# A change to a kernel

A Trainium2 kernel in raw Bass. Each change is traced through the code before it is run; then its result is given, and at the end why.

## The inputs

From the reference program:

~~~python
kernel_name = 'mk_gnn_resnorm_d4_gnn_r8_2c6a7d'
~~~

The reference program's inputs, by name, type and shape:

~~~text
x: float32 [12500, 32]
src: int32 [400000]
dst: int32 [400000]
edge_attr_2: float32 [400000, 2]
edge_attr_3: float32 [400000, 3]
edge_attr_5: float32 [400000, 5]
edge_weight: float32 [400000]
edge_weight1: float32 [400000, 1]
L0_gnn_W: float32 [6, 8, 8]
L1_gnn_weight: float32 [4, 4, 32, 32]
L2_gnn_g: float32 [32, 96]
L2_gnn_mu: float32 [3, 2]
L2_gnn_sigma: float32 [3, 2]
L2_gnn_root: float32 [32, 32]
L2_gnn_bias: float32 [32]
L3_gnn_w1: float32 [1, 64]
L3_gnn_b1: float32 [64]
L3_gnn_w2: float32 [64, 384]
L3_gnn_b2: float32 [384]
~~~

## The kernel

This version passes the check below. Parts that the changes do not touch are left out, as marked.

~~~python
import concourse.bass as bass
from concourse import mybir
from contextlib import ExitStack
import math
F32 = mybir.dt.float32
I32 = mybir.dt.int32
U32 = mybir.dt.uint32
BF16 = mybir.dt.bfloat16
ALU = mybir.AluOpType
ACT = mybir.ActivationFunctionType
AX = mybir.AxisListType
N, E = 12500, 400000
P = 128
TP = E // P
NP, NJ = 125, 100
T = 25
BODY = 5
# ... lines 18 to 40 left out
def nth4(i, k):
    return i + 1 + k // 4
def nth2(i, k):
    return 2 * i + k // 2 + 1
class Count:
    def __init__(self, h):
        self.h, self.n, self.i, self.per, self.first = h, 0, None, 0, 0
    def up(self, by=1):
        self.n += by
        return self.h
# ... lines 51 to 53 left out
        self.i, self.per, self.first = i, per, self.n
# ... lines 55 to 57 left out
def gnn_kernel(nc, x, src, dst, ea2, ea3, ea5, ew, ew1, W0, W1, G2, MU, SG, ROOT, BIAS, w1, b1, w2, b2, out):
    ctx = ExitStack()
    with ctx:
# ... lines 61 to 66 left out
        def sem(name):
            if name not in sems:
                sems[name] = ctx.enter_context(nc.semaphore("m_" + name))
            return sems[name]
        scan_d = dram("scan", [E, 32])
# ... lines 72 to 81 left out
        mask = sb("mask", [P, TP])
        xs = sb("x", [P, NJ * 32])
        agg = sb("agg", [P, NJ * 32])
        ta = sb("ta", [P, NJ * 32])
# ... lines 86 to 116 left out
        class Carve:
            def __init__(self, at=0):
                self.at = at
            def __call__(self, n, dt=F32):
                o = self.at
                self.at += n
                assert self.at <= ARENA, self.at
# ... lines 124 to 127 left out
        dv = Count(sem("dv"))
# ... lines 129 to 132 left out
        mk = {}
        barriers = {}
        def barrier(e, name):
# ... lines 136 to 138 left out
            e.sem_inc(idle2 if name == "sync" else idle, 1)
        def held(e):
            e.sem_inc(idle, 1)
# ... lines 142 to 145 left out
        r3 = lambda a: a[0:NP, :].rearrange("p (j c) -> p j c", c=32)
        bj = lambda a: a[0:NP, :].unsqueeze(2).to_broadcast([NP, NJ, 32])
        C5 = NB // P
        cv = Carve()
# ... lines 150 to 159 left out
        for layer in (0, 2):
            cv = Carve(16000 if layer == 0 else 0)
            S = 512 if layer == 0 else 384
            tb[layer] = (cv(128), [cv(S) for _ in range(2)], [cv(NP) for _ in range(2)])
        cv = Carve()
# ... lines 165 to 178 left out
        iob = iop.unsqueeze(1).to_broadcast([P, 5, 125])
        R5s = psall[:, 0:640].rearrange("p (s b) -> p s b", s=5)[:, :, 0:125]
        cv = Carve(4000)
        swa, swi, spos = cv(TP), cv(TP, I32), cv(TP)
        cv = Carve()
# ... lines 184 to 190 left out
        assert cv.at <= TOP
        hv = hb_.rearrange("p (s b) -> p s b", s=5)
        cv = Carve()
# ... lines 194 to 197 left out
        S1.at = [cv(2 * T) for _ in range(4)]
        S1.si = [cv(32 * (T + 1)) for _ in range(2)]
        S1.so = [cv(32 * (T + 1)) for _ in range(2)]
        S1.siv = [a.rearrange("p (f t) -> p f t", f=32) for a in S1.si]
        S1.sov = [a.rearrange("p (f t) -> p f t", f=32) for a in S1.so]
# ... lines 203 to 211 left out
        assert cv.at <= TOP
        S1.tv = ps[7][:, 0:4 * T]
        S1.cen = ps[7][:, 200:204]
        S1.mr = psall[:, 2048:2048 + 32 * (T + 1)]
        S1.mrv = S1.mr.rearrange("p (f t) -> p f t", f=32)
        QUADS = [(4 * g, 4) for g in range(6)] + [(24, 1)]
# ... lines 218 to 220 left out
        for layer in range(3):
# ... lines 222 to 226 left out
            L.gb = [cv(T * L.CW) for _ in range(3)]
# ... lines 228 to 230 left out
            L.msk = xr if layer == 1 else mask
            L.at = [cv(T * L.AW) for _ in range(3)]
            L.si = [cv(32 * (T + 1)) for _ in range(2)]
            L.so = [cv(32 * (T + 1)) for _ in range(2)]
            L.mr = psall[:, 2048:2048 + 32 * (T + 1)]
            L.row = [cv(32 * T) for _ in range(2)]
            L.siv = [a.rearrange("p (f t) -> p f t", f=32) for a in L.si]
            L.sov = [a.rearrange("p (f t) -> p f t", f=32) for a in L.so]
            L.mrv = L.mr.rearrange("p (f t) -> p f t", f=32)
            L.sit = [a[:, :, 1:T + 1].rearrange("p f t -> p t f") for a in L.siv]
# ... lines 241 to 244 left out
            def ptmp(n, L=L):
                o = L.poff
                L.poff += T * n
                assert L.poff <= 512, L.poff
                return ps[6][:, o:o + T * n].rearrange("p (t c) -> p t c", t=T)
            def tmp(n, L=L):
                o = L.off
                L.off += T * n
                assert L.off <= L.sm.shape[1], L.off
# ... lines 254 to 256 left out
            if layer == 0:
                L.s1x, L.sn, L.Q, L.a0, L.bm = ptmp(5), ptmp(3), ptmp(9), ptmp(1), tmp(1)
                assert cv.at <= TOP, cv.at
            elif layer == 1:
                L.rows = [a.rearrange("p (t c) -> p t c", c=33) for a in L.at]
                L.OH = [cv(T * NJ) for _ in range(2)]
            elif layer == 2:
# ... lines 264 to 266 left out
        cv = Carve()
        L3 = Layer()
        L3.gb = [cv(T * 32).rearrange("p (t c) -> p t c", t=T) for _ in range(4)]
        L3.idx = [cv(T, U32) for _ in range(4)]
        L3.fr = [cv(T * 9) for _ in range(2)]
        L3.HS = [cv(P * T) for _ in range(2)]
        L3.ds = [cv(P * T) for _ in range(2)]
        L3.sif, L3.sof, L3.mrf = ([cv(32 * (T + 1)) for _ in range(2)] for _ in range(3))
        L3.si, L3.so, L3.mr = ([a.rearrange("p (f t) -> p f t", f=32) for a in b] for b in (L3.sif, L3.sof, L3.mrf))
# ... lines 276 to 285 stand in the diff
        def b3(a, n):
            return a.unsqueeze(3).to_broadcast([P, a.shape[1], a.shape[2], n])
        def bm2(a, n):
            return a.unsqueeze(2).to_broadcast([P, a.shape[1], n, a.shape[2]])
        def tt(i, k):
            return i * (T * BODY) + k * T
        def after(e):
            e.wait_ge(dv.h, dv.now())
# ... lines 294 to 314 left out
        def vector_setup(e):
            e.wait_ge(sem("ld_dst"), 16)
            e.tensor_copy(dstf, dsti).then_inc(dv.up(), 1)
            e.memset(mask[:, 0:1], 0.0).then_inc(dv.up(), 1)
            after(e)
            e.tensor_tensor(mask[:, 1:TP], dstf[:, 1:TP], dstf[:, 0:TP - 1], ALU.is_equal).then_inc(dv.up(), 1)
            e.tensor_scalar(q2[:, 0:TP], dstf, dstf[:, 0:1], None, ALU.is_equal).then_inc(dv.up(), 1)
            after(e)
            e.tensor_reduce(fef[:, :], q2[:, 0:TP], AX.X, ALU.add).then_inc(dv.up(), 1)
# ... lines 324 to 340 left out
            e.tensor_tensor(ohh, hhi.unsqueeze(2).to_broadcast([P, C5, 125]), io125[:, :].unsqueeze(1).to_broadcast([P, C5, 125]), ALU.is_equal).then_inc(dv.up(), 1)
            e.tensor_tensor(ohl, hlo.unsqueeze(2).to_broadcast([P, C5, NJ]), io125[:, 0:NJ].unsqueeze(1).to_broadcast([P, C5, NJ]), ALU.is_equal).then_inc(dv.up(), 1)
# ... lines 343 to 363 left out
        def vector_ends(e):
# ... lines 365 to 369 left out
            for j in range(NJ):
# ... lines 371 to 374 left out
                e.tensor_reduce(icf[0:NP, j:j + 1], junk[0:NP, 0:BL], AX.X, ALU.add).then_inc(dv.up(), 1)
# ... lines 376 to 432 left out
        def onehot(e, n, sl):
            return e.tensor_tensor(O[sl], h5[:, :, bass.ds(n, 1)].to_broadcast([P, 5, 125]), iob, ALU.is_equal)
        def vector_starts(e):
            e.tensor_copy(hb_.rearrange("p (s b) -> p s b", s=5), R5s).then_inc(dv.up(), 1)
            after(e)
            e.tensor_reduce(tot, hv.rearrange("p s b -> p b s"), AX.X, ALU.add).then_inc(dv.up(), 1)
# ... lines 439 to 463 left out
            for b in range(0, 125, 25):
                after(e)
                e.tensor_tensor(
                    big.rearrange("p (t b) -> p t b", t=26), cum[0:NP, b:b + 25].unsqueeze(1).to_broadcast([NP, 26, 25]),
                    tid[0:NP].unsqueeze(2).to_broadcast([NP, 26, 25]), ALU.is_le).then_inc(dv.up(), 1)
                after(e)
                e.tensor_reduce(bst[0:NP, 0:26], big.rearrange("p (t b) -> p t b", t=26), AX.X, ALU.add).then_inc(dv.up(), 1)
# ... lines 471 to 493 left out
        def vector_chunk1(e, c, i, k):
            s4, s2 = k % 4, k % 2
            n0 = dv.n
            def up(ins, name=None):
                ins.then_inc(dv.up(), 1)
                if name:
                    ST[name] = dv.n - n0
            def prev():
                e.wait_ge(dv.h, c * PER1 + (mk["base1"] + dv.n - n0))
# ... lines 503 to 511 left out
            def row(q):
# ... lines 513 to 520 left out
            def mix(g):
                t0, n = QUADS[g]
# ... lines 523 to 530 left out
            e.wait_ge(sem(f"at1_{s4}"), nth4(0 if i is None else i, k) * 16)
            e.wait_ge(sem("p1_b"), c * 2 + 2)
            up(e.tensor_tensor(S1.tent.rearrange("p (q m) -> p q m", m=4), S1.at[s4].unsqueeze(2).to_broadcast([P, 2 * T, 4]),
                               S1.cen.unsqueeze(1).to_broadcast([P, 2 * T, 4]), ALU.subtract), "tent")
            up(e.tensor_copy(S1.siv[s2][:, :, 0:1], S1.sov[1 - s2][:, :, T:T + 1]))
            e.wait_ge(sem("p1_si"), c + 5)
            prev()
            up(e.tensor_tensor_scan(S1.so[s2], S1.mr, S1.si[s2], 0.0, ALU.mult, ALU.add), "scan")
            e.wait_ge(sem("p1_b"), c * 2 + 3)
            e.wait_ge(sem("p1_t"), c * 7 + 7)
            prev()
            outer(0, 12, "oA")
            outer(12, T, "oB")
            row(0)
            row(1)
            rank(0)
            row(2)
            e.wait_ge(sem("p1_b"), c * 2 + 4)
            e.wait_ge(sem(f"sc{s4}"), (0 if i is None else i * 400) + (416 if k == 4 else 16))
            mix(0)
            rank(1)
            row(3)
            mix(1)
            rank(2)
            row(4)
# ... lines 556 to 566 left out
            prev()
            up(e.tensor_copy(pq, pi))
            prev()
            up(e.scalar_tensor_tensor(out=pa, in0=pq, scalar=float(NT1), in1=pa, op0=ALU.mult, op1=ALU.add))
            prev()
            up(e.tensor_copy(S1.adr[s4], pa), "adr")
            assert dv.n - n0 == PER1, dv.n - n0
        def vector_spread(e):
            e.memset(S1.mrv[:, :, 0:1], 0.0).then_inc(dv.up(), 1)
            e.tensor_copy(S1.cen, cst[:, 0:4]).then_inc(dv.up(), 1)
            for a in range(2):
                e.memset(S1.so[a], 0.0).then_inc(dv.up(), 1)
# ... lines 579 to 581 left out
            with e.Fori(0, 31) as i:
# ... lines 583 to 585 left out
        def vector_table2(e):
            for j in range(1):
                e.tensor_tensor(
                    xr[0:NP, 0:NJ * 32].rearrange("p (j c) -> p j c", c=32), xs[0:NP, :].rearrange("p (j c) -> p j c", c=32),
                    biasg[0:NP, :].unsqueeze(1).to_broadcast([NP, NJ, 32]), ALU.add).then_inc(dv.up(), 1)
# ... lines 591 to 598 left out
        def vector_layer0(e, L, i, k):
            s, s2 = k % 3, k % 2
# ... lines 601 to 604 left out
            tv = lambda o, w_: L.at[s][:, o * T:(o + w_) * T].rearrange("p (t c) -> p t c", t=T)
            g0 = L.gb[s].rearrange("p (t c) -> p t c", t=T)
            S = L.sit[s2]
# ... lines 608 to 644 left out
            e.tensor_reduce(S[:, :, 8:32], w7.rearrange("p m t c -> p t c m"), AX.X, ALU.add).then_inc(dv.up(), 1)
            e.tensor_reduce(S[:, :, 0:8], w4, AX.X, ALU.add).then_inc(dv.up(), 1)
        def vector_layer1(e, L, i, k):
            s, s2 = k % 3, k % 2
            b_, ago = BEFORE2[k]
            ohv = L.OH[s2].rearrange("p (t c) -> p t c", t=T)
            e.wait_ge(sem(f"ro1_{s}"), nth3(i, k) * 16)
            e.wait_ge(sem("pe_S"), ((i - ago) * 5 + b_ + 1) * 2 + 10)
            e.tensor_tensor(ohv, L.rows[s][:, :, 32:33].to_broadcast([P, T, NJ]), iop[:, 0:NJ].unsqueeze(1).to_broadcast([P, T, NJ]), ALU.is_equal).then_inc(dv.up(), 1)
            mk[1, "g", k] = dv.n
        def vector_directions(e, L, i, k):
            s = k % 3
            Y = L.YS[s].rearrange("p (t c j) -> p t c j", t=T, c=3)
            a3 = L.dirs[s].rearrange("p (t d) -> p t d", d=3)
            n_ = Y[:, :, 0]
# ... lines 660 to 664 left out
            e.tensor_reduce(n2, SQ, AX.X, ALU.add).then_inc(dv.up(), 1)
# ... lines 666 to 670 left out
            e.tensor_tensor(n_[:, :, 0:2], a3[:, :, 1:3], n2.to_broadcast([P, T, 2]), ALU.mult).then_inc(dv.up(), 1)
            e.tensor_tensor(n_[:, :, 2:3], a3[:, :, 0:1], n2, ALU.mult).then_inc(dv.up(), 1)
            mk[2, "Rn", k] = dv.n
            after(e)
            e.tensor_scalar(sg, n_[:, :, 2:3], 0.0, 2.0, ALU.is_ge, ALU.mult).then_inc(dv.up(), 1)
# ... lines 676 to 678 left out
            e.tensor_tensor(rs, sg, n_[:, :, 2:3], ALU.add).then_inc(dv.up(), 1)
            e.tensor_tensor(sx, sg, n_[:, :, 0:1], ALU.mult).then_inc(dv.up(), 1)
# ... lines 681 to 683 left out
            e.tensor_tensor(rxy, n_[:, :, 0:2], rs.to_broadcast([P, T, 2]), ALU.mult).then_inc(dv.up(), 1)
            after(e)
            e.tensor_tensor(fa, rxy, sx.to_broadcast([P, T, 2]), ALU.mult).then_inc(dv.up(), 1)
            e.tensor_tensor(fb, n_[:, :, 0:2], rxy[:, :, 1:2].to_broadcast([P, T, 2]), ALU.mult).then_inc(dv.up(), 1)
# ... lines 688 to 693 left out
            e.tensor_scalar(Y[:, :, 2, 2:3], n_[:, :, 1:2], -1.0, None, ALU.mult).then_inc(dv.up(), 1)
            mk[2, "Y", k] = dv.n
        def vector_layer2(e, L, i, k):
            s, s2 = k % 3, k % 2
            vector_directions(e, L, i, k)
            g0 = L.gb[s].rearrange("p (t c) -> p t c", t=T)
            a2 = L.at[s].rearrange("p (t d) -> p t d", d=2)
# ... lines 701 to 703 left out
            e.tensor_tensor(DV, bm2(a2, 3), mug[:, :].rearrange("p (k d) -> p k d", k=3).unsqueeze(1).to_broadcast([P, T, 3, 2]), ALU.subtract).then_inc(dv.up(), 1)
# ... lines 705 to 707 left out
            e.tensor_tensor(DF, DF, sgg[:, :].unsqueeze(1).to_broadcast([P, T, 6]), ALU.mult).then_inc(dv.up(), 1)
            after(e)
            e.tensor_reduce(GS, DV, AX.X, ALU.add).then_inc(dv.up(), 1)
            mk[2, "gs", k] = dv.n
            wv = L.work.rearrange("p (q c) -> p q c", c=32)
            e.wait_ge(sem("ac_gs"), i * 5 + k + 1)
            e.wait_ge(sem(f"g2_{s}"), nth3(i, k) * 400)
            e.tensor_tensor(
                wv, g0.rearrange("p t (q c) -> p (t q) c", c=32),
                L.GSP.rearrange("p t (q o) -> p (t q) o", o=1).to_broadcast([P, 3 * T, 32]), ALU.mult).then_inc(dv.up(), 1)
# ... lines 718 to 823 stand in the diff
                e.memset(L3.mr[a][:, :, 0:1], 0.0).then_inc(dv.up(), 1)
# ... lines 825 to 841 stand in the diff
            L = layers[layer]
            e.memset(L.mrv[:, :, 0:1], 0.0).then_inc(dv.up(), 1)
            if layer == 1:
                e.tensor_copy(iop, io125[:, :]).then_inc(dv.up(), 1)
            for a in (0, 1):
                e.memset(L.so[a], 0.0).then_inc(dv.up(), 1)
            barrier(e, "vector")
            per = mk[layer, "per"] = 5 * (DV_CHUNK[layer] + 2)
            its = IT1 if layer == 1 else IT
            np_ = L.np_
            with e.Fori(0, its) as i:
                dv.enter(i, per)
                for k in range(BODY):
                    s2 = k % 2
                    vector_body[layer](e, L, i, k)
                    prev = L.sov[(k - 1) % 2] if k else L.sov[(BODY - 1) % 2]
                    after(e)
                    e.tensor_copy(L.siv[s2][0:np_, :, 0:1], prev[0:np_, :, T:T + 1]).then_inc(dv.up(), 1)
# ... lines 860 to 865 left out
                    e.tensor_tensor_scan(L.so[s2][0:np_], L.mr[0:np_], L.si[s2][0:np_], 0.0, ALU.mult, ALU.add).then_inc(dv.up(), 1)
                    mk[layer, "scan", k] = dv.n
            dv.leave(its)
        def vector_ends_of(e, layer):
            barrier(e, "vector")
            if layer != 1:
                so_ = L3.so[0] if layer == 3 else layers[layer].sov[(BODY - 1) % 2]
                e.tensor_copy(tails[:, :].unsqueeze(2), so_[:, :, T:T + 1]).then_inc(dv.up(), 1)
# ... lines 874 to 886 left out
            if layer == 2:
                e.tensor_tensor(r3(agg), r3(agg), bj(rc), ALU.mult).then_inc(dv.up(), 1)
# ... lines 889 to 893 left out
            e.tensor_reduce(mean[0:NP, :], r3(xs), AX.X, ALU.add).then_inc(dv.up(), 1)
# ... lines 895 to 897 left out
            e.tensor_tensor(r3(xs), r3(xs), bj(mean), ALU.subtract).then_inc(dv.up(), 1)
            after(e)
            e.tensor_tensor(ta[0:NP, :], xs[0:NP, :], xs[0:NP, :], ALU.mult).then_inc(dv.up(), 1)
            after(e)
            e.tensor_reduce(var[0:NP, :], r3(ta), AX.X, ALU.add).then_inc(dv.up(), 1)
# ... lines 903 to 908 left out
            e.tensor_tensor(r3(xs), r3(xs), bj(sd), ALU.mult).then_inc(dv.up(), 1)
# ... lines 910 to 949 left out
        def scalar_table(e, layer):
            _, st, xT = tb[layer]
            w = 128 if layer == 0 else 96
            for g in range(25):
# ... lines 954 to 957 left out
                e.activation(xT[s], ps[6 + s][:, 0:NP], ACT.Copy).then_inc(sem(f"t{layer}_xT"), 1)
                for q in range(4):
# ... lines 960 to 963 left out
                    e.activation(st[s][0:NP, w * q:w * q + w], ps[n % 6][0:NP, 0:w], ACT.Copy).then_inc(sem(f"t{layer}_out"), 1)
        def scalar_chunk1(e, c, i, k):
            i_ = 0 if i is None else i
            s4, s2 = k % 4, k % 2
            e.wait_ge(sem(f"sc{s4}"), (0 if i is None else i * 400) + (416 if k == 4 else 16))
            e.activation(S1.pay[s4].rearrange("p (t c) -> p t c", c=33)[:, :, 32:33], lo[:, bass.ds(c * T, T)].unsqueeze(2), ACT.Copy).then_inc(sem("p1_lo"), 1)
            e.wait_ge(sem(f"inj1_{s4}"), nth4(i_, k) * 16)
            e.wait_ge(dv.h, v1(c - 1, "scan"))
            e.activation(S1.siv[s2][:, :, 1:T + 1].rearrange("p f t -> p t f"), S1.inj[s4].rearrange("p (t f) -> p t f", t=T), ACT.Copy)
            e.activation(S1.mrv[:, :, 1:T + 1], mask[:, bass.ds(c * T, T)].unsqueeze(1).to_broadcast([P, 32, T]), ACT.Copy).then_inc(sem("p1_si"), 1)
# ... lines 974 to 977 left out
            for d, o_ in ((1, S1.tv), (0, S1.tu)):
                e.activation(o_.rearrange("p (t m) -> p t m", t=T), te[:, :, d], ACT.Relu, scale=-1.0 / H3C, bias=ones[:, 0:1]).then_inc(sem("p1_b"), 1)
            for g, (t0, n) in enumerate(QUADS):
# ... lines 981 to 983 left out
                e.activation(S1.xT[xb][:, 0:128 * n], ps[6][:, 0:128 * n], ACT.Copy).then_inc(sem("p1_x"), 1)
        def scalar_spread(e):
            e.sem_inc(sem("p1_b"), 2)
            e.sem_inc(sem("p1_si"), 4)
            e.sem_inc(sem("p1_x"), 1)
            barrier(e, "scalar")
            e.wait_ge(sem("ld_wt1"), 64)
            e.activation(S1.wt.rearrange("p (o a) -> p o a", a=4), S1.wl.rearrange("p (a o) -> p o a", a=4), ACT.Copy).then_inc(sem("p1_w"), 1)
            scalar_chunk1(e, 0, None, 0)
            with e.Fori(0, 31) as i:
                for k in range(1, 5):
                    scalar_chunk1(e, i * 4 + k, i, k)
        def scalar_layer1(e, L, i, k):
            s2 = k % 2
            for h_, (ta_, tb_) in enumerate(((0, 16), (16, 25))):
                bk = 2 * s2 + h_
                e.wait_ge(sem("pe_S"), (i * 5 + k) * 2 + h_ + 11)
                e.activation(L.sit[s2][0:NJ, ta_:tb_, :], ps[bk][0:NJ, 0:32 * (tb_ - ta_)].rearrange("p (t c) -> p t c", c=32), ACT.Copy).then_inc(sem("ac_S"), 1)
        def scalar_layer2(e, L, i, k):
# ... lines 1003 to 1006 left out
            e.activation(L.GSP, L.GS, ACT.Exp, scale=-0.5).then_inc(sem("ac_gs"), 1)
        def scalar_hidden3(e, i, k, c):
            s2 = k % 2
            e.wait_ge(sem(f"ds3_{s2}"), nth2(i, k) * 16)
            e.wait_ge(sem("pe_r"), c * 25 + 25)
            e.activation(L3.HS[s2][0:64], L3.ds[s2][0:64], ACT.Relu, scale=w1c[:, 0:1], bias=w1c[:, 1:2]).then_inc(sem("ac_h"), 1)
        def scalar_frames3(e, i, k):
# ... lines 1014 to 1042 stand in the diff
            for a in range(2):
# ... lines 1044 to 1054 stand in the diff
            L = layers[layer]
            barrier(e, "scalar")
            its = IT1 if layer == 1 else IT
            np_ = L.np_
            per = mk[layer, "per"]
            e.sem_inc(sem(f"rowc{layer}"), 2)
            for k in range(2):
                e.sem_inc(sem(f"rowd{layer}_{k}"), 16)
            if layer == 1:
                e.sem_inc(sem("ac_S"), 10)
            with e.Fori(0, its) as i:
                for k in range(BODY):
                    s2 = k % 2
                    e.wait_ge(dv.h, i * per + mk[layer, "scan", k - 1] if k else (i - 1) * per + mk[layer, "scan", BODY - 1])
                    e.activation(L.mrv[:, :, 1:T + 1], L.msk[:, bass.ds(tt(i, k), T)].unsqueeze(1).to_broadcast([P, 32, T]), ACT.Copy).then_inc(sem(f"am{layer}"), 1)
                    if layer == 1:
                        scalar_layer1(e, L, i, k)
                    elif layer == 2:
                        scalar_layer2(e, L, i, k)
                    e.wait_ge(dv.h, i * per + mk[layer, "scan", k])
                    e.wait_ge(sem(f"rowd{layer}_{s2}"), (i * (3 - s2) + k // 2 + 1) * 16)
                    e.activation(L.row[s2][0:np_].rearrange("p (t f) -> p t f", t=T), L.sov[s2][0:np_, :, 1:T + 1].rearrange("p f t -> p t f"), ACT.Copy).then_inc(sem(f"rowc{layer}"), 1)
                    e.wait_ge(sem(f"rowc{layer}"), i * 5 + k + 3)
                    e.dma_start(
                        scan_d[0:np_ * L.tp_, :].rearrange("(p t) f -> p (t f)", p=np_)[:, bass.ds(tt(i, k) * 32, T * 32)], L.row[s2][0:np_]).then_inc(sem(f"rowd{layer}_{s2}"), 16)
            for s2 in range(2):
                e.wait_ge(sem(f"rowd{layer}_{s2}"), (its * (3 - s2) + 1) * 16)
# ... lines 1082 to 1142 left out
        def tensor_chunk1(e, c, k):
            def turn(g):
                t0, n = QUADS[g]
                e.wait_ge(dv.h, v1(c, "oA" if t0 < 12 else "oB"))
                e.wait_ge(sem("p1_x"), c * 7 + (g + 1))
                for t in range(n):
                    m = e.transpose(ps[6][:, 128 * t:128 * t + 128], S1.xb[:, 128 * (t0 + t):128 * (t0 + t) + 128], ident[:, :])
                m.then_inc(sem("p1_t"), 1)
            def weigh(g):
                t0, n = QUADS[g]
# ... lines 1153 to 1177 left out
        def tensor_spread(e):
            e.sem_inc(sem("p1_t"), 7)
            e.sem_inc(sem("p1_y"), 2)
# ... lines 1181 to 1183 left out
            with e.Fori(0, 31) as i:
# ... lines 1185 to 1190 left out
        def tensor_layer1(e, L, i, k):
            s2 = k % 2
            ohv = L.OH[s2].rearrange("p (t c) -> p t c", t=T)
            e.wait_ge(dv.h, i * mk[1, "per"] + mk[1, "g", k])
            for h_, (ta_, tb_) in enumerate(((0, 16), (16, 25))):
                bk = 2 * s2 + h_
                b_, ago = BEFORE2[k]
                e.wait_ge(sem("ac_S"), ((i - ago) * 5 + b_) * 2 + h_ + 1 + 10)
                for t in range(ta_, tb_):
                    m = e.matmul(ps[bk][0:NJ, 32 * (t - ta_):32 * (t - ta_) + 32], ohv[:, t], L.rows[k % 3][:, t, 0:32], start=True, stop=True)
                m.then_inc(sem("pe_S"), 1)
        def tensor_chunk3(e, c, k):
# ... lines 1203 to 1209 stand in the diff
            e.sem_inc(sem("pe_r"), 50)
            barrier(e, "tensor")
            tensor_chunk3(e, 0, 0)
            with e.Fori(0, 31) as i:
                for k in range(1, 5):
                    tensor_chunk3(e, i * 4 + k, k)
        def tensor_edges(e, layer):
            L = layers[layer]
            if layer == 0:
                both(e, ones[0:1, :], zr[0:1].rearrange("p (a b) -> p a b", a=5)[:, :, 0:125], True).then_inc(sem("cnt_pe"), 5)
            if layer == 1:
                e.sem_inc(sem("pe_S"), 10)
            barrier(e, "tensor")
            body = {0: tensor_layer0, 1: tensor_layer1}
            if layer in body:
                with e.Fori(0, IT1 if layer == 1 else IT) as i:
# ... lines 1226 to 1267 left out
        def gpsimd_ends(e):
            e.wait_ge(dv.h, mk["bidx"])
            for j in range(NJ):
                if j > 2:
                    e.wait_ge(dv.h, mk["blk", j - 3])
                e.indirect_dma_start(
                    blk[j % 6][0:NP], None, dblk, bass.IndirectOffsetOnAxis(ap=bidx[0:NP, j:j + 1], axis=0)).then_inc(sem(f"bg{j % 3}"), 16)
        def gpsimd_chunk1(e, c, i, k):
            s4 = k % 4
# ... lines 1277 to 1280 left out
            for t in range(T):
                e.indirect_dma_start(
                    pay_d, bass.IndirectOffsetOnAxis(ap=S1.adr[s4][:, t:t + 1], axis=0), S1.pay[s4][:, 33 * t:33 * t + 33], None).then_inc(sem(f"sc{s4}"), 16)
        def gpsimd_spread(e):
            for s in range(4):
                e.indirect_dma_start(
                    S1.pay[s][:, 0:32], None, scan_d, bass.IndirectOffsetOnAxis(ap=fe[:, 0:1], axis=0)).then_inc(sem(f"sc{s}"), 16)
            barrier(e, "gpsimd")
            gpsimd_chunk1(e, 0, None, 0)
            with e.Fori(0, 31) as i:
                for k in range(1, 5):
                    gpsimd_chunk1(e, i * 4 + k, i, k)
            for s in range(4):
                e.wait_ge(sem(f"sc{s}"), (32 if s == 0 else 31) * 400 + 16)
            held(e)
        def gpsimd_chunk3(e, c, i, k):
# ... lines 1297 to 1303 stand in the diff
                    L3.gb[s][:, t], None, T3_d, bass.IndirectOffsetOnAxis(ap=L3.idx[s][:, t:t + 1], axis=0)).then_inc(sem(f"g3_{s}"), 16)
        def gpsimd_edges3(e):
            barrier(e, "gpsimd")
            gpsimd_chunk3(e, 0, 0, 0)
            with e.Fori(0, 31) as i:
                for k in range(1, 5):
                    gpsimd_chunk3(e, i * 4 + k, i, k)
        def gpsimd_edges(e, layer):
# ... lines 1312 to 1315 left out
            with e.Fori(0, IT) as i:
                for k in range(BODY):
# ... lines 1318 to 1323 left out
                    for t in range(T):
                        e.indirect_dma_start(
                            L.gb[s][:, t * L.CW:(t + 1) * L.CW], None, L.tab,
                            bass.IndirectOffsetOnAxis(ap=L.idx[s][:, t:t + 1], axis=0)).then_inc(sem(f"g{layer}_{s}"), 16)
        def gpsimd_ends_of(e, layer):
# ... lines 1329 to 1331 left out
            if layer != 1:
                e.indirect_dma_start(frow[:, :], None, scan_d, bass.IndirectOffsetOnAxis(ap=fe[:, 0:1], axis=0)).then_inc(sem(f"frow{layer}"), 16)
                e.wait_ge(dv.h, mk[layer, "frow"])
                e.indirect_dma_start(scan_d, bass.IndirectOffsetOnAxis(ap=fe[:, 0:1], axis=0), frow[:, :], None).then_inc(sem(f"frow{layer}"), 16)
# ... lines 1336 to 1338 left out
            for j in range(NJ):
                e.indirect_dma_start(
                    agg[0:NP, 32 * j:32 * j + 32], None, scan_d,
                    bass.IndirectOffsetOnAxis(ap=(endb if layer == 1 else endi)[0:NP, j:j + 1], axis=0), bounds_check=E - 1, oob_is_err=False).then_inc(sem(f"ng{layer}"), 16)
            if layer == 0:
                e.wait_ge(dv.h, mk[0, "xs"])
                for j in range(NJ):
                    e.indirect_dma_start(
                        inj_d, bass.IndirectOffsetOnAxis(ap=begi[0:NP, j:j + 1], axis=0), xs[0:NP, 32 * j:32 * j + 32], None).then_inc(sem("injs"), 16)
                e.wait_ge(sem("st_x1"), 16)
                e.indirect_dma_start(frow[:, :], None, X1_d, bass.IndirectOffsetOnAxis(ap=d0i[:, :].bitcast(U32), axis=0)).then_inc(sem("ld_d0"), 16)
# ... lines 1350 to 1408 left out
        def sync_chunk1(e, c, k):
            s4 = k % 4
            e.wait_ge(sem("p1_si"), c + 1)
            e.sem_inc(idle2, 1)
            e.dma_start(S1.inj[s4], inj_d[0:E, :].rearrange("(p t) f -> p (t f)", p=P)[:, bass.ds(c * (32 * T), 32 * T)]).then_inc(sem(f"inj1_{s4}"), 16)
            e.wait_ge(dv.h, v1(c - 4, "tent"))
            e.sem_inc(idle2, 1)
            e.dma_start(S1.at[s4], ea2.rearrange("(p t) d -> p (t d)", p=P)[:, bass.ds(c * (2 * T), 2 * T)]).then_inc(sem(f"at1_{s4}"), 16)
        def sync_spread(e):
            barrier(e, "sync")
            for b in range(4):
                e.dma_start(S1.wl[32 * b:32 * b + 32].rearrange("p (a o) -> p a o", o=32), W1[:, b].rearrange("a i o -> i a o")).then_inc(sem("ld_wt1"), 16)
            sync_chunk1(e, 0, 0)
            with e.Fori(0, 31) as i:
                for k in range(1, 5):
                    sync_chunk1(e, i * 4 + k, k)
# ... lines 1425 to 1431 stand in the diff
            s = k % 2
            e.dma_start(L3.fr[s], Y_d[:, bass.ds(c * (T * 9), T * 9)]).then_inc(sem(f"fr3_{s}"), 16)
            e.dma_start(L3.ds[s][0:64], ew_d.rearrange("(o c) -> o c", o=1)[:, bass.ds(c * (P * T), P * T)].to_broadcast([64, P * T])).then_inc(sem(f"ds3_{s}"), 16)
        def sync_edges3(e):
            barrier(e, "sync")
            sync_rows3(e, 0, 0, 0)
            sync_attr3(e, 0, 0)
            sync_attr3(e, 1, 1)
            with e.Fori(0, 31) as i:
                for k in range(1, 5):
                    c = i * 4 + k
                    sync_rows3(e, c, i, k)
                    e.wait_ge(sem("ac_M"), c)
                    e.sem_inc(idle2, 1)
# ... lines 1446 to 1451 stand in the diff
            if layer == 2:
                for k in range(3):
                    e.sem_inc(sem(f"yst{k}"), 16)
            its = IT1 if layer == 1 else IT
            with e.Fori(0, its) as i:
                for k in range(BODY):
                    s = k % 3
# ... lines 1459 to 1464 left out
                    e.sem_inc(idle2, 1)
                    if layer == 1:
                        e.dma_start(L.at[s], pay_d.rearrange("(p t) c -> p (t c)", p=P)[:, bass.ds(tt(i, k) * 33, T * 33)]).then_inc(sem(f"ro1_{s}"), 16)
                    else:
                        e.dma_start(L.idx[s].bitcast(I32), src_v[:, bass.ds(tt(i, k), T)]).then_inc(sem(f"ix{layer}_{s}"), 16)
                    if layer == 0:
                        for o, w_, a_ in ((0, 1, ew1), (1, 3, ea3), (4, 5, ea5)):
                            e.dma_start(L.at[s][:, o * T:(o + w_) * T], a_.rearrange("(p t) d -> p (t d)", p=P)[:, bass.ds(tt(i, k) * w_, T * w_)]).then_inc(sem(f"at0_{s}"), 16)
                        e.dma_start(pay_d.rearrange("(p t) c -> p (t c)", p=P)[:, bass.ds(i * 4290 + k * 858, 858)], agg[:, 0:858]).then_inc(sem("fill_p"), 16)
                        e.dma_start(inj_d[0:E, :].rearrange("(p t) f -> p (t f)", p=P)[:, bass.ds(tt(i, k) * 32, 800)], agg[:, 858:1658]).then_inc(sem("fill_z"), 16)
                    elif layer == 2:
                        e.dma_start(L.at[s], ea2.rearrange("(p t) d -> p (t d)", p=P)[:, bass.ds(tt(i, k) * 2, T * 2)]).then_inc(sem(f"at2_{s}"), 16)
                        e.wait_ge(dv.h, (i - ago) * per + mk[2, "Rn", b_])
                        e.sem_inc(idle2, 1)
                        e.dma_start(L.dirs[s], ea3.rearrange("(p t) d -> p (t d)", p=P)[:, bass.ds(tt(i, k) * 3, T * 3)]).then_inc(sem(f"dr2_{s}"), 16)
                    if layer == 2:
                        e.wait_ge(dv.h, i * per + mk[2, "Y", k])
                        e.sem_inc(idle2, 1)
                        e.dma_start(Y_d[:, bass.ds(tt(i, k) * 9, T * 9)], L.YS[s]).then_inc(sem(f"yst{s}"), 16)
# ... lines 1484 to 1486 left out
            if layer == 2:
                e.dma_start(Y_d[:, TP * 9:(TP + T) * 9], L.YS[1]).then_inc(sem("yst1"), 16)
                for k, last in ((0, 3), (1, 4), (2, 2)):
                    e.wait_ge(sem(f"yst{k}"), nth3(its - 1, last) * 16 + (32 if k == 1 else 16))
# ... lines 1491 to 1558 left out
~~~

## The check

Each version is built for the chip and then run in the instruction-level simulator with its race detector on. The run must end, and the outputs must be finite and agree with the reference within bounds. A version can fail by a data race, a semaphore race, a deadlock, NaN or inf, wrong values, a read of memory that it has not written, or a refusal by the build. The simulator fills memory that was never written with NaN and refuses most reads of bytes that still belong to an earlier tile.

## Change 1, to the kernel above

~~~diff
--- before.py
+++ after.py
@@ -276,10 +276,12 @@
         L3.sit = [a[:, :, 1:T + 1].rearrange("p f t -> p t f") for a in L3.si]
         L3.row = [cv(32 * T) for _ in range(2)]
         L3.prod = [cv(3 * 512).rearrange("p (t c) -> p t c", t=3) for _ in range(3)]
-        L3.sums = cv(T * 32).rearrange("p (t c) -> p t c", t=T)
-        L3.G = cv(T * 48).rearrange("p (t c) -> p t c", t=T)
+        L3.sums = [cv(T * 32).rearrange("p (t c) -> p t c", t=T) for _ in range(2)]
+        L3.G = [cv(T * 16).rearrange("p (t c) -> p t c", t=T) for _ in range(2)]
+        L3.GE = [cv(T * 32).rearrange("p (t a c) -> p t a c", t=T, a=2) for _ in range(2)]
         L3.gp = [cv(T * 24) for _ in range(3)]
-        L3.bp = [cv(T * 24) for _ in range(3)]
+        L3.bp = [ta[:, T * 24 * a:T * 24 * (a + 1)] for a in range(3)]
+        L3.gv = L3.gp[1].rearrange("p (t c v) -> p t c v", t=T, c=3)
         GROUPS = [(3 * g, 3) for g in range(8)] + [(24, 1)]
         BANK = [3 * (g % 2) for g in range(8)] + [6]
         frp = [ps[7][:, 225 * a:225 * a + 225].rearrange("p (t c j) -> p t c j", t=T, c=3) for a in range(2)]
@@ -718,106 +720,121 @@
             mk[2, "g", k] = dv.n
             after(e)
             e.tensor_reduce(L.sit[s2], L.work.rearrange("p (t q c) -> p t c q", t=T, q=3), AX.X, ALU.add).then_inc(dv.up(), 1)
-        GR, RED, FIN, SCAN, MUL = 7, 4, (4, 6, 8, 9, 10, 11, 12, 13), 13, 14
-        PER3 = 48
-        def v3(c, n):
-            return c * PER3 + (mk["base3"] + n)
-        def v3_mul(g):
-            return 16 if g == 0 else 15 + 4 * g
-        def v3_red(g):
-            return 20 + 4 * g
-        def vector_chunk3(e, c, i, k):
-            begin, ends = not isinstance(i, str), i is not None
-            i_ = 0 if i is None else i
-            s4, s2, p2 = k % 4, k % 2, (k - 1) % 2
-            up = lambda ins: ins.then_inc(dv.up(), 1)
-            prev = lambda n: e.wait_ge(dv.h, v3(c, n))
-            def skip(n):
-                prev(n - 1)
-                e.sem_inc(dv.up(), 1)
-            f_ = L3.gb[s4][:, :, 8:32].rearrange("p t (v j) -> p t v j", v=8)
-            gp = [a.rearrange("p (t c v) -> p t c v", t=T, c=3) for a in L3.gp]
-            bp = [a.rearrange("p (t u o) -> p t u o", t=T, u=8) for a in L3.bp]
-            Gf = L3.G.rearrange("p t (c q v) -> p t c q v", c=3, q=2)[:, :, :, 1]
-            Sv = L3.sums[:, :, 8:32].rearrange("p t (c u) -> p t c u", c=3)
-            S = L3.sit[p2][:, :, 8:32].rearrange("p t (u o) -> p t u o", u=8)
-            def along(j):
-                up(e.tensor_tensor(gp[j], f_[:, :, :, j].unsqueeze(2).to_broadcast([P, T, 3, 8]),
-                                   frp[s2][:, :, :, j:j + 1].to_broadcast([P, T, 3, 8]), ALU.mult))
-            def back(q):
-                up(e.tensor_tensor(bp[q], Sv[:, :, q].unsqueeze(3).to_broadcast([P, T, 8, 3]),
-                                   frp[p2][:, :, q].unsqueeze(2).to_broadcast([P, T, 8, 3]), ALU.mult))
-            if begin:
-                e.wait_ge(sem(f"g3_{s4}"), nth4(i_, k) * 400)
-                e.wait_ge(sem("ac_M"), c + 1)
-                e.wait_ge(dv.h, v3(c - 1, GR))
-                for j in range(3):
-                    along(j)
-            else:
-                for n in range(1, 4):
-                    skip(n)
-            if ends:
-                last_sums(e, v3(c - 1, v3_mul(8)))
-            else:
-                skip(4)
-            if begin:
-                prev(2)
-                up(e.tensor_tensor(L3.gp[0], L3.gp[0], L3.gp[1], ALU.add))
-            else:
-                skip(5)
-            if ends:
-                prev(4)
-                e.wait_ge(sem("ac_M"), c + 1)
-                back(0)
-            else:
-                skip(6)
-            if begin:
-                prev(5)
-                up(e.tensor_tensor(Gf, gp[0], gp[2], ALU.add))
-            else:
-                skip(7)
-            if not ends:
-                for n in range(8, 14):
-                    skip(n)
-                return
-            back(1)
-            back(2)
-            prev(8)
-            up(e.tensor_tensor(L3.bp[0], L3.bp[0], L3.bp[1], ALU.add))
-            up(e.tensor_copy(L3.si[p2][:, :, 0:1], L3.so[s2][:, :, T:T + 1]))
-            prev(10)
-            up(e.tensor_tensor(S, bp[0], bp[2], ALU.add))
-            prev(12)
-            e.wait_ge(sem("ac_0"), c)
-            e.wait_ge(sem("rowc3"), c)
-            up(e.tensor_tensor_scan(L3.sof[p2], L3.mrf[p2], L3.sif[p2], 0.0, ALU.mult, ALU.add))
-        def sums(e, g):
-            t0, n = GROUPS[g]
-            e.tensor_reduce(L3.sums[:, t0:t0 + n].rearrange("p t c -> p (t c)"),
-                            L3.prod[g % 3][:, 0:n].rearrange("p t (b v) -> p (t b) v", v=16), AX.X, ALU.add).then_inc(dv.up(), 1)
-        def last_sums(e, done):
-            e.wait_ge(dv.h, done)
-            sums(e, 8)
-        def vector_groups3(e, c):
+        ORDER = ("mA0 mB0 mA1 mB1 r0 bk0 mA2 mB2 r1 bk1 mA3 mB3 r2 bk2 ba mA4 mB4 r3 ca bs mA5 mB5 r4 sc al0 al1 "
+                 "mA6 mB6 r5 al2 aa mA7 mB7 r6 ag mA8 mB8 r7 r8").split()
+        PER3 = len(ORDER)
+        AT3 = {name: n + 1 for n, name in enumerate(ORDER)}
+        BACK3, NEXT3 = ("bk0", "bk1", "bk2", "ba", "ca", "bs", "sc"), ("al0", "al1", "al2", "aa", "ag")
+        def v3(c, name):
+            return c * PER3 + (mk["base3"] + AT3[name])
+        def along3(e, k, j):
+            f_ = L3.gb[k % 4][:, :, 8:32].rearrange("p t (v j) -> p t v j", v=8)
+            return e.tensor_tensor(L3.gp[j].rearrange("p (t c v) -> p t c v", t=T, c=3), f_[:, :, :, j].unsqueeze(2).to_broadcast([P, T, 3, 8]),
+                                   frp[k % 2][:, :, :, j:j + 1].to_broadcast([P, T, 3, 8]), ALU.mult)
+        def back3(e, k, q):
+            Sv = L3.sums[k % 2][:, :, 8:32].rearrange("p t (c u) -> p t c u", c=3)
+            return e.tensor_tensor(L3.bp[q].rearrange("p (t u o) -> p t u o", t=T, u=8), Sv[:, :, q].unsqueeze(3).to_broadcast([P, T, 8, 3]),
+                                   frp[k % 2][:, :, q].unsqueeze(2).to_broadcast([P, T, 8, 3]), ALU.mult)
+        def vector_chunk3(e, c, i, k, first=False, last=False):
+            s2, p2 = k % 2, (k - 1) % 2
             R = psall[:, :].rearrange("p (b c) -> p b c", c=512)
-            for g, (t0, n) in enumerate(GROUPS):
+            done = lambda name: e.wait_ge(dv.h, v3(c, name))
+            done_before = lambda name: e.wait_ge(dv.h, v3(c - 1, name))
+            def skip(names):
+                done_before(ORDER[-1]) if names[0] == ORDER[0] else done(ORDER[AT3[names[0]] - 2])
+                e.sem_inc(dv.up(len(names)), len(names))
+            def mul(g):
+                t0, n = GROUPS[g]
                 Rg = R[:, BANK[g]:BANK[g] + n]
                 pr = L3.prod[g % 3][:, 0:n]
-                Gt = L3.G[:, t0:t0 + n]
                 if g == 0:
                     e.wait_ge(sem("ac_G"), c + 1)
                 e.wait_ge(sem("pe_r"), c * 25 + (t0 + n + 50))
-                e.wait_ge(dv.h, v3(c, RED) if g == 2 else v3(c, v3_red(g - 3)) if g > 2 else v3(c - 1, v3_red(g + 6)))
+                done(f"r{g - 3}") if g > 2 else done_before(f"r{g + 6}")
                 e.tensor_tensor(
                     pr[:, :, 0:256].rearrange("p t (b v) -> p t b v", v=16), Rg[:, :, 0:256].rearrange("p t (b v) -> p t b v", v=16),
-                    Gt[:, :, 0:16].unsqueeze(2).to_broadcast([P, n, 16, 16]), ALU.mult).then_inc(dv.up(), 1)
-                for a in range(2):
-                    e.tensor_tensor(
-                        pr[:, :, 256 + 128 * a:384 + 128 * a].rearrange("p t (u v) -> p t u v", u=8), Rg[:, :, 256:384].rearrange("p t (u v) -> p t u v", u=8),
-                        Gt[:, :, 16 + 16 * a:32 + 16 * a].unsqueeze(2).to_broadcast([P, n, 8, 16]), ALU.mult).then_inc(dv.up(), 1)
-                if g:
-                    e.wait_ge(dv.h, v3(c, v3_mul(g - 1)))
-                    sums(e, g - 1)
+                    L3.G[s2][:, t0:t0 + n].unsqueeze(2).to_broadcast([P, n, 16, 16]), ALU.mult).then_inc(dv.up(), 1)
+                e.tensor_tensor(
+                    pr[:, :, 256:512], Rg[:, :, 256:384].unsqueeze(2).to_broadcast([P, n, 2, 128]),
+                    L3.GE[s2][:, t0:t0 + n].rearrange("p t a v -> p (t a) v").unsqueeze(2).to_broadcast([P, 2 * n, 8, 16]), ALU.mult).then_inc(dv.up(), 1)
+            def red(g):
+                t0, n = GROUPS[g]
+                done(f"mB{g}")
+                if g == 0:
+                    e.wait_ge(sem("ac_0"), c)
+                e.tensor_reduce(L3.sums[s2][:, t0:t0 + n].rearrange("p t c -> p (t c)"),
+                                L3.prod[g % 3][:, 0:n].rearrange("p t (b v) -> p (t b) v", v=16), AX.X, ALU.add).then_inc(dv.up(), 1)
+            def along(j):
+                if j == 0:
+                    e.wait_ge(sem(f"g3_{(k + 1) % 4}"), nth4(i, k + 1) * 400)
+                    e.wait_ge(sem("ac_M"), c + 2)
+                    done_before("ag")
+                along3(e, k + 1, j).then_inc(dv.up(), 1)
+            if first:
+                back_ = lambda *names: skip(names)
+            else:
+                back_ = lambda *names: [vector_back3(e, c, k, n) for n in names]
+            mul(0)
+            mul(1)
+            red(0)
+            back_("bk0")
+            mul(2)
+            red(1)
+            back_("bk1")
+            mul(3)
+            red(2)
+            back_("bk2", "ba")
+            mul(4)
+            red(3)
+            back_("ca", "bs")
+            mul(5)
+            red(4)
+            back_("sc")
+            if last:
+                skip(("al0", "al1"))
+            else:
+                along(0)
+                along(1)
+            mul(6)
+            red(5)
+            if last:
+                skip(("al2", "aa"))
+            else:
+                along(2)
+                done("al1")
+                e.tensor_tensor(L3.gp[0], L3.gp[0], L3.gp[1], ALU.add).then_inc(dv.up(), 1)
+            mul(7)
+            red(6)
+            if last:
+                skip(("ag",))
+            else:
+                done("aa")
+                e.wait_ge(sem("ac_G"), c + 1)
+                e.tensor_tensor(L3.gv, L3.gp[0].rearrange("p (t c v) -> p t c v", t=T, c=3),
+                                L3.gp[2].rearrange("p (t c v) -> p t c v", t=T, c=3), ALU.add).then_inc(dv.up(), 1)
+            mul(8)
+            red(7)
+            red(8)
+        def vector_back3(e, c, k, name):
+            s2, p2 = k % 2, (k - 1) % 2
+            if name in ("bk0", "bk1", "bk2"):
+                if name == "bk0":
+                    e.wait_ge(dv.h, v3(c - 1, "r8"))
+                back3(e, k - 1, int(name[2])).then_inc(dv.up(), 1)
+            elif name == "ba":
+                e.wait_ge(dv.h, v3(c, "bk1"))
+                e.tensor_tensor(L3.bp[0], L3.bp[0], L3.bp[1], ALU.add).then_inc(dv.up(), 1)
+            elif name == "ca":
+                e.tensor_copy(L3.si[p2][:, :, 0:1], L3.so[s2][:, :, T:T + 1]).then_inc(dv.up(), 1)
+            elif name == "bs":
+                e.wait_ge(dv.h, v3(c, "ba"))
+                bp = [a.rearrange("p (t u o) -> p t u o", t=T, u=8) for a in L3.bp]
+                e.tensor_tensor(L3.sit[p2][:, :, 8:32].rearrange("p t (u o) -> p t u o", u=8), bp[0], bp[2], ALU.add).then_inc(dv.up(), 1)
+            else:
+                e.wait_ge(dv.h, v3(c, "bs"))
+                e.wait_ge(sem("ac_0"), c)
+                e.wait_ge(sem("rowc3"), c)
+                e.tensor_tensor_scan(L3.sof[p2], L3.mrf[p2], L3.sif[p2], 0.0, ALU.mult, ALU.add).then_inc(dv.up(), 1)
         def vector_edges3(e):
             for a in range(2):
                 e.memset(L3.sof[a], 0.0).then_inc(dv.up(), 1)
@@ -825,17 +842,32 @@
                 e.memset(L3.HS[a][64:65], 1.0).then_inc(dv.up(), 1)
             after(e)
             barrier(e, "vector")
+            e.wait_ge(sem("g3_0"), 400)
+            e.wait_ge(sem("ac_M"), 1)
+            for j in range(3):
+                along3(e, 0, j).then_inc(dv.up(), 1)
+            after(e)
+            e.tensor_tensor(L3.gp[0], L3.gp[0], L3.gp[1], ALU.add).then_inc(dv.up(), 1)
+            after(e)
+            e.tensor_tensor(L3.gv, L3.gp[0].rearrange("p (t c v) -> p t c v", t=T, c=3),
+                            L3.gp[2].rearrange("p (t c v) -> p t c v", t=T, c=3), ALU.add).then_inc(dv.up(), 1)
             mk["base3"] = dv.n
-            vector_chunk3(e, 0, None, 0)
-            vector_groups3(e, 0)
-            assert dv.n == v3(1, 0), (dv.n, v3(1, 0))
-            with e.Fori(0, 31) as i:
+            vector_chunk3(e, 0, 0, 0, first=True)
+            assert dv.n == mk["base3"] + PER3
+            with e.Fori(0, 30) as i:
                 for k in range(1, 5):
                     vector_chunk3(e, i * 4 + k, i, k)
-                    vector_groups3(e, i * 4 + k)
-            dv.n = v3(125, 0)
-            vector_chunk3(e, 125, "end", 125)
-            assert dv.n == v3(125, 13)
+            for k in range(1, 5):
+                vector_chunk3(e, 120 + k, 30, k, last=k == 4)
+            dv.n = mk["base3"] + 125 * PER3
+            n = 0
+            for name in BACK3:
+                e.wait_ge(dv.h, mk["base3"] + 125 * PER3 + n)
+                if AT3[name] - 1 > n:
+                    e.sem_inc(dv.h, AT3[name] - 1 - n)
+                vector_back3(e, 125, 125, name)
+                n = AT3[name]
+            dv.n = v3(125, "sc")
         vector_body = [vector_layer0, vector_layer1, vector_layer2]
         DV_CHUNK = {0: 27, 1: 1, 2: 25}
         def vector_edges(e, layer):
@@ -1014,29 +1046,38 @@
             s2 = k % 2
             e.wait_ge(sem(f"fr3_{s2}"), nth2(i, k) * 16)
             e.activation(ps[7][:, 225 * s2:225 * s2 + 225], L3.fr[s2], ACT.Copy).then_inc(sem("ac_M"), 1)
-        def scalar_chunk3(e, c, i, k):
-            i_ = 0 if i is None else i
-            s4, p2 = k % 4, (k - 1) % 2
-            if not isinstance(i, str):
-                e.wait_ge(dv.h, v3(c, GR))
-                e.activation(L3.G[:, :, 0:8], L3.gb[s4][:, :, 0:8], ACT.Copy)
-                e.activation(L3.G[:, :, 16:24], L3.G[:, :, 40:48], ACT.Copy, scale=-1.0)
-                e.activation(L3.G[:, :, 32:40], L3.G[:, :, 24:32], ACT.Copy).then_inc(sem("ac_G"), 1)
-            if i is not None:
-                e.wait_ge(dv.h, v3(c, RED))
-                e.activation(L3.sit[p2][:, :, 0:8], L3.sums[:, :, 0:8], ACT.Copy).then_inc(sem("ac_0"), 1)
-                e.wait_ge(dv.h, v3(c, SCAN))
-            if not isinstance(i, str):
-                e.activation(L3.mr[k % 2][:, :, 1:T + 1], mask[:, bass.ds(c * T, T)].unsqueeze(1).to_broadcast([P, 32, T]), ACT.Copy)
-                scalar_frames3(e, i_, k + 1)
-            if i is not None:
-                n_ = nth2(0, 124) if isinstance(i, str) else nth2(i, k - 1)
-                e.wait_ge(sem(f"rowd3_{p2}"), n_ * 16)
-                e.activation(L3.row[p2].rearrange("p (t f) -> p t f", t=T), L3.so[p2][:, :, 1:T + 1].rearrange("p f t -> p t f"), ACT.Copy).then_inc(sem("rowc3"), 1)
-                e.wait_ge(sem("rowc3"), c + 2)
-                e.dma_start(scan_d.rearrange("(p t) f -> p (t f)", p=P)[:, bass.ds((c - 1) * (T * 32), T * 32)], L3.row[p2]).then_inc(sem(f"rowd3_{p2}"), 16)
-            if not isinstance(i, str):
-                scalar_hidden3(e, i_, k + 1, c + 1)
+        def scalar_split3(e, k):
+            G, GE = L3.G[k % 2], L3.GE[k % 2]
+            e.activation(G[:, :, 0:8], L3.gb[k % 4][:, :, 0:8], ACT.Copy)
+            e.activation(G[:, :, 8:16], L3.gv[:, :, 0], ACT.Copy)
+            e.activation(GE[:, :, 0, 0:8], L3.gv[:, :, 2], ACT.Copy, scale=-1.0)
+            e.activation(GE[:, :, 1, 0:8], L3.gv[:, :, 1], ACT.Copy)
+            e.activation(GE[:, :, :, 8:16], L3.gv[:, :, 1:3], ACT.Copy).then_inc(sem("ac_G"), 1)
+        def scalar_part3(e, c, k):
+            e.wait_ge(dv.h, v3(c - 1, "r8"))
+            e.activation(L3.sit[(k - 1) % 2][:, :, 0:8], L3.sums[(k - 1) % 2][:, :, 0:8], ACT.Copy).then_inc(sem("ac_0"), 1)
+        def scalar_row3(e, c, i, k):
+            p2 = (k - 1) % 2
+            e.wait_ge(dv.h, v3(c, "sc"))
+            e.wait_ge(sem(f"rowd3_{p2}"), nth2(i, k - 1) * 16)
+            e.activation(L3.row[p2].rearrange("p (t f) -> p t f", t=T), L3.so[p2][:, :, 1:T + 1].rearrange("p f t -> p t f"), ACT.Copy).then_inc(sem("rowc3"), 1)
+            e.wait_ge(sem("rowc3"), c + 2)
+            at = (c - 1) * (T * 32)
+            e.dma_start(scan_d.rearrange("(p t) f -> p (t f)", p=P)[:, at:at + T * 32] if isinstance(c, int) else
+                        scan_d.rearrange("(p t) f -> p (t f)", p=P)[:, bass.ds(at, T * 32)], L3.row[p2]).then_inc(sem(f"rowd3_{p2}"), 16)
+        def scalar_chunk3(e, c, i, k, first=False, last=False):
+            if not first:
+                scalar_part3(e, c, k)
+            e.activation(L3.mr[k % 2][:, :, 1:T + 1], mask[:, bass.ds(c * T, T)].unsqueeze(1).to_broadcast([P, 32, T]), ACT.Copy)
+            if not last:
+                scalar_hidden3(e, i, k + 1, c + 1)
+                e.wait_ge(dv.h, v3(c, "bk2"))
+                scalar_frames3(e, i, k + 1)
+            if not first:
+                scalar_row3(e, c, i, k)
+            if not last:
+                e.wait_ge(dv.h, v3(c, "ag"))
+                scalar_split3(e, k + 1)
         def scalar_edges3(e):
             barrier(e, "scalar")
             e.sem_inc(sem("rowc3"), 2)
@@ -1044,11 +1085,16 @@
                 e.sem_inc(sem(f"rowd3_{a}"), 16)
             scalar_frames3(e, 0, 0)
             scalar_hidden3(e, 0, 0, 0)
-            scalar_chunk3(e, 0, None, 0)
-            with e.Fori(0, 31) as i:
+            e.wait_ge(dv.h, mk["base3"])
+            scalar_split3(e, 0)
+            scalar_chunk3(e, 0, 0, 0, first=True)
+            with e.Fori(0, 30) as i:
                 for k in range(1, 5):
                     scalar_chunk3(e, i * 4 + k, i, k)
-            scalar_chunk3(e, 125, "end", 125)
+            for k in range(1, 5):
+                scalar_chunk3(e, 120 + k, 30, k, last=k == 4)
+            scalar_part3(e, 125, 125)
+            scalar_row3(e, 125, 31, 1)
             e.wait_ge(sem("rowd3_0"), 16 * (63 + 1))
             e.wait_ge(sem("rowd3_1"), 16 * (62 + 1))
         def scalar_edges(e, layer):
@@ -1203,7 +1249,7 @@
             e.wait_ge(sem("ac_h"), c + 1)
             hv_ = L3.HS[k % 2][0:65].rearrange("h (p t) -> h p t", p=P)
             for g, (t0, n) in enumerate(GROUPS):
-                e.wait_ge(dv.h, v3(c - 1, v3_mul(8)) if g == 8 else v3(c, v3_mul(g - 2)) if g > 1 else v3(c - 1, v3_mul(g + 6)))
+                e.wait_ge(dv.h, v3(c - 1, "mB8") if g == 8 else v3(c, f"mB{g - 2}") if g > 1 else v3(c - 1, f"mB{g + 6}"))
                 for t in range(n):
                     e.matmul(ps[BANK[g] + t][:, 0:384], hv_[:, :, t0 + t], w2r[:, :], start=True, stop=True).then_inc(sem("pe_r"), 1)
         def tensor_edges3(e):
@@ -1297,7 +1343,7 @@
             s = k % 4
             e.wait_ge(sem(f"ix3_{s}"), nth4(i, k) * 16)
             held(e)
-            e.wait_ge(dv.h, v3(c - 4, MUL))
+            e.wait_ge(dv.h, v3(c - 4, "mA0"))
             held(e)
             for t in range(T):
                 e.indirect_dma_start(
@@ -1425,7 +1471,7 @@
             e.wait_ge(sem("ld_wt1"), 64)
         def sync_rows3(e, c, i, k):
             s = k % 4
-            e.wait_ge(dv.h, v3(c - 4, MUL))
+            e.wait_ge(dv.h, v3(c - 4, "mA0"))
             e.sem_inc(idle2, 1)
             e.dma_start(L3.idx[s].bitcast(I32), src_v[:, bass.ds(c * T, T)]).then_inc(sem(f"ix3_{s}"), 16)
         def sync_attr3(e, c, k):
@@ -1446,6 +1492,8 @@
                     e.wait_ge(sem("ac_h"), c)
                     e.sem_inc(idle2, 1)
                     sync_attr3(e, c + 1, k + 1)
+            e.wait_ge(sem("fr3_1"), 16 * 63)
+            e.wait_ge(sem("ds3_1"), 16 * 63)
         def sync_edges(e, layer):
             L = layers[layer]
             barrier(e, "sync")
~~~

### Trace

1. The hunks in order.
- Carving: `L3.sums`, `L3.G` become pairs, `L3.GE` is new, `L3.bp` moves into `ta`, and `L3.gv` views `gp[1]`.
- Vector chunk: `ORDER`/`AT3` replace the numbered steps. The two expanded multiplies become one, and back work of chunk c-1 and along work of c+1 are interleaved.
- - Vector edges: a prologue makes `gv` of chunk 0; the loop has 30 trips, then chunks 121 to 124 and tail 125 follow.
- Scalar: split, part, row, hidden and frames are reordered; frames and hidden of 125 are gone.
- Tensor, gpsimd, sync: the waits are renamed.
- Sync end: waits on `fr3_1` and `ds3_1` are added.

2. Does `ORDER` match emission? The names number 6+4+5+5+6+5+4+4 = 39. The calls run mul0, mul1, red0, bk0, mul2, red1, bk1, mul3, red2, bk2, ba, mul4, red3, ca, bs, mul5, red4, sc, al0, al1, mul6, red5, al2, aa, mul7, red6, ag, mul8, red7, red8. That is the list. Thus bk2=14, ba=15, ca=19, bs=20, sc=24, ag=35, r8=39. A skip waits for the preceding name and then adds its length, so no bump overtakes a multiply. Tail: before bk0 it adds 5, then bk0 gives 6; before bk1 it adds 3, then 10; sc ends at 24. Counts agree.

3. Space. In floats: gb 3200, idx 100, fr 450, HS 6400, ds 6400, scan buffers 4992, row 1600, prod 4608, sums 1600, G 800, GE 1600, gp 1800, total 33550. The old total is 33350, so growth is 800 bytes. The value of `ARENA` is left out, so the margin is not shown. `bp` needs 1800 of `ta`'s 3200 floats. Printed uses of `ta` are vector work in `vector_ends_of`, outside the chunk loop and behind a barrier. No printed layer-3 line reads it otherwise.

4. Is the merged mB legal and right? For n=3, out is [P,3,256], in0 is [P,3,2,128] with a zero step, and in1 is [P,6,8,16]. Each has 768 elements per partition and at most three free dimensions, the form the Trainium skill's scalar-operands page gives for tensor_tensor (three 3-D patterns). GE steps t by 32 and a by 16, so `(t a)` merges. Only in0 is in PSUM. The flat order is t, a, u, v in all three. The shapes differ as written; whether the builder demands equal shapes is not printed, so this stays a residual risk. Values: old a=0 used `G[16:32]` = [-c2, c1] and a=1 used [c1, c2]. New GE gives -gv2, gv1 and gv1, gv2, identical.

5. Can split race on `gv`, `G` or `gb`? `ag` of c writes `gv`; ACT waits `v3(c, "ag")`, then reads it and raises `ac_G` to c+2. The next overwrite of `gp[1]` is al1 of c+1, after mul(0) of c+1, which waited `ac_G` >= c+2. Split writes G[(k+1)%2], last read by multiplies of c-1, all before ag(c). For `gb`, along reads chunk c+1 after `nth4(i, k + 1) * 400`: c=0 slot 1 needs 400; k=4, i=0 is chunk 5, slot 1, needing 800. Gather c waits mA0(c-4), which follows both along (run in c-5) and split for c-4. Closed.

6. Bank 7 holds both frame halves, so can ACT write one while DVE reads the other? The PSUM page of the Trainium skill makes same bank and quadrant the hazard. ACT waits `v3(c, "bk2")` before `scalar_frames3`; by then along of c-1 and back of c have finished. The next DVE reader is al0 of c, which waits `ac_M` >= c+2. Initial frames give 1 and chunk 0's give 2, matching. The prologue waits 1 and completes before base3, while chunk 0 frames wait for base3+14. Chunk 124 writes no frames and tail 125 reads half 0, still frame 124. Closed.

7. Matmul banks: group g=2 uses banks 0 to 2 after mB0; g=0 waits mB6 of c-1, g=1 waits mB7, and g=8 on bank 6 waits mB8. DVE waits `c * 25 + (t0 + n + 50)`, the whole group. No bank is held by both engines.

8. `sums`, `si`, `so`, `mr`. red(0) of c writes sums[s2], last read by part3(c-1) and by back in c-1; `ac_0` >= c and the DVE waits cover both. part3(c) waits r8(c-1), so `si[p2]` is past the scan of c-2. The mask write to `mr[k%2]` follows part3(c), after scan c-1, the last reader of that half. At c=0 the first mask has no prior scan. Scan c reads `mr[p2]`, written by ACT in c-1 before part3(c) raised `ac_0`, and the PSUM page of the Trainium skill calls ScalarE's queue strict FIFO. `ca` at c=1 reads so[1], zeroed by the memset. bs waits ba (15), which covers bk2 (14); sc waits bs (20), which covers ca (19).
`prod` reuse: mul0 waits r6 of c-1, mul3 waits r0, mul8 waits r5, each the last reader of that slot.

9. Could the new ACT order deadlock? For middle chunk 60: part3 waits r8(59). Hidden for 61 waits pe_r 61*25+25 = 1550, which is 50 plus the 60 chunks 0 to 59; those matmuls need nothing later. Its ds load needs ac_M and ac_h >= 60, raised by frames and hidden of 59 during chunk 58. Frames wait bk2(60), which needs split and hidden of 60, done in chunk 59. Row waits sc(60), before al0; scan needs rowc3 >= 60, reached by row3(58): 2+58. Then DVE's al0 finds ac_M = 62 and the gather of 61, whose idx wait is mA0(57). ACT's final wait is ag(60). No cycle.

10. Last trips. Chunk 124 skips al0, al1, al2, aa and ag, so its r8 is still 39. ACT part3(125) copies sums[0]; row3(125, 31, 1) waits rowd3_0 >= 63*16 (62 even stores plus the initial 16). Its store offset is 124*800 = 99200, ending at 100000 = 3125*32. Row totals of 64 and 63 match the final waits. Sync loads chunk 125 into slot 1, so odd loads 1 to 125 number 63, exactly the added `16 * 63` waits; nobody reads that unused load. Frame counts: k=4 in trip 0 gives chunk 5, nth2(0,5)=3, its third odd load.

11. Early waits: `v3(c - 4, "mA0")` at c=3 is base3-38, already past after the barrier (base3-5). At c=0 it is lower still. The vector prologue needs only gather 0 and frame 0, both issued without waiting for DVE counts beyond base3. No stall.

12. Weighing: orders, counts, values and bank ownership close. The riskiest new access is DVE's along read of bank 7 next to ACT's frame write; `e.wait_ge(sem("ac_M"), c + 2)` and `e.wait_ge(dv.h, v3(c, "bk2"))` close it. What remains is the build: mB's unequal operand shapes and the unseen arena limit with 800 more bytes. No printed line refuses either, so a pass is expected.

Verdict before the run: it passes the check (chance of passing: 75 in 100).

### Result

The version passed the check. It also gave the right result on a Trainium2 chip.

## Why change 1 passed

A near version failed with a semaphore race:

~~~text
SemaphoreRace: The program ends on core 0 but no engine of the core is ordered after these semaphore increments. Wait for each on core 0 before the program ends (a plain Pool drain also waits for Pool's own DMAs):
  semaphore $221 m_ds3_1: SP (I-13016) (incremented it to 1008)
  semaphore $222 m_fr3_1: SP (I-13011) (incremented it to 1008)
~~~

From that version to this one:

~~~diff
--- before.py
+++ after.py
@@ -1493,4 +1493,6 @@
                     e.sem_inc(idle2, 1)
                     sync_attr3(e, c + 1, k + 1)
+            e.wait_ge(sem("fr3_1"), 16 * 63)
+            e.wait_ge(sem("ds3_1"), 16 * 63)
         def sync_edges(e, layer):
             L = layers[layer]
~~~

The easiest place to break is a load that the change leaves without a consumer. Sync still runs `with e.Fori(0, 31) as i:` with `sync_attr3(e, c + 1, k + 1)`, so at c = 124 it loads frames and edge data for a chunk 125 that does not exist. The earlier kernel's ScalarE also ran `scalar_frames3(e, i_, k + 1)` and `scalar_hidden3(e, i_, k + 1, c + 1)` at c = 124. Their waits, at `nth2(30, 5)` = 63, reached 63 × 16 = 1008 on both semaphores and so protected those loads. The new `if not last:` removes both calls there.

Odd chunks 1 to 125 make 63 loads, so both semaphores end at 1008, the value the message gives for `m_fr3_1` and `m_ds3_1`. The near version differs only by lacking `e.wait_ge(sem("fr3_1"), 16 * 63)` and `e.wait_ge(sem("ds3_1"), 16 * 63)`. No engine was then ordered after the last SP increments, I-13011 and I-13016.

The deciding rule comes from the message: before the program ends, some engine of the core must be ordered after every DMA's increment, and for these SP loads that takes a wait. The DMA page supports the threshold: only the full 16 per load means all its data has landed. What the near version would do on a chip is not run.

The trace in hindsight. The forecast was right. Step 10 decided the end of the program: it counted 63 odd loads, matched them to `16 * 63`, and saw that nobody reads the last one. It did not say what those waits prevent, and step 12 ranked bank 7 as the riskiest access instead. Steps 3 and 4 left doubts on unseen facts, `ARENA` and the builder's treatment of mB's unequal operand shapes; the pass settles both for this kernel, since it built with 800 more bytes, and the result on the chip was right too.

To carry over. When a change peels off a last iteration and drops its consumers, check whether another engine's loop still issues the loads they waited for, and that some engine waits for the full final count before the program ends.
